# A change to a kernel

A Trainium2 kernel in Tile for eight cores. Each change is traced through the code before it is run; then its result is given, and at the end why.

## The inputs

From the reference program:

~~~python
kernel_name = 'mk_audio_tower_d1_tok_audfeat512_r4_81dd2d'
~~~

The reference program's inputs, by name, type and shape, before any split over the cores:

~~~text
x: bfloat16 [32, 125, 24]
L0_tok_W: bfloat16 [128, 120]
L0_tok_b: bfloat16 [128]
L0_tok_gamma: bfloat16 [128]
L0_tok_beta: bfloat16 [128]
L0_attn_Wq: bfloat16 [128, 128]
L0_attn_bq: bfloat16 [128]
L0_attn_Wk: bfloat16 [128, 128]
L0_attn_bk: bfloat16 [128]
L0_attn_Wv: bfloat16 [128, 128]
L0_attn_bv: bfloat16 [128]
L0_attn_Wo: bfloat16 [128, 128]
L0_attn_bo: bfloat16 [128]
L0_ffn_gate_w: bfloat16 [16, 128]
L0_ffn_re_w1: bfloat16 [16, 128, 512]
L0_ffn_re_b1: bfloat16 [16, 512]
L0_ffn_re_w2: bfloat16 [16, 512, 128]
L0_ffn_re_b2: bfloat16 [16, 128]
L0_ffn_se_w1: bfloat16 [2, 128, 512]
L0_ffn_se_b1: bfloat16 [2, 512]
L0_ffn_se_w2: bfloat16 [2, 512, 128]
L0_ffn_se_b2: bfloat16 [2, 128]
~~~

## The kernel

This version passes the check below.

~~~python
import contextlib
import ml_dtypes
import numpy as np
import concourse.bass as bass
import concourse.tile as tile
from concourse import mybir
BF = mybir.dt.bfloat16
F32 = mybir.dt.float32
ACTF = mybir.ActivationFunctionType
OP = mybir.AluOpType
AX = mybir.AxisListType
T, NB, NT, H, F, E, SH = 121, 4, 484, 128, 512, 16, 2
PN = 2 * T
NE = E + SH
ALL8 = [list(range(8))]
def input_shard_spec():
    return {"x": (("core_a", "core_b", "hbm"), None, None)}
def _consts():
    p = np.arange(128)
    ident = np.eye(128, dtype=np.float32)
    cols = np.zeros((128, 8), np.float32)
    cols[:, 0] = (p // 16) % 2 == 0
    cols[:, 1] = (p // 16) % 2 == 1
    cols[:, 2] = -(p % 32 == 16).astype(np.float32)
    cols[:, 3] = -(p % 32 == 0).astype(np.float32)
    cols[:, 4] = p == 127
    cols[:, 5] = -0.5 * (p != 127)
    a = np.concatenate([ident, cols], 1).astype(ml_dtypes.bfloat16)
    blk = (p[:, None] // 16 == p[None, :] // 16).astype(np.float32)
    cen = ident - 1.0 / 128
    cen0 = cen.copy()
    cen0[:, 127] = 0.0
    mean = np.full((128, 128), 1.0 / 128, np.float32)
    b = np.concatenate([blk, cen, cen0, mean], 1).astype(ml_dtypes.bfloat16)
    return a, b
def kernel(tc, ins, outs):
    nc = tc.nc
    V, S, G, PE = nc.vector, nc.scalar, nc.gpsimd, nc.tensor
    out = outs[0]
    ca_np, cb_np = _consts()
    ca_d = nc.inline_tensor(ca_np, name="ca_tab")
    cb_d = nc.inline_tensor(cb_np, name="cb_tab")
    ET = mybir.EngineType
    with contextlib.ExitStack() as st:
        st.enter_context(tc.manual_schedule(engines={ET.PE, ET.Activation, ET.DVE, ET.SP}))
        cp = st.enter_context(tc.sbuf_pool(name="const", bufs=1))
        wp = st.enter_context(tc.sbuf_pool(name="weights", bufs=1))
        fr = cp.tile([T, NB, 120], BF, name="fr")
        nc.sync.dma_start(out=fr[:], in_=bass.AP(ins["x"][:, :, :].tensor, 0, [[24, T], [3000, NB], [1, 120]]))
        ca = cp.tile([128, 136], BF, name="ca")
        nc.scalar.dma_start(out=ca[:], in_=ca_d[:, :])
        idb = ca[:, 0:128]
        wc = cp.tile([128, 120], BF, name="wc")
        nc.sync.dma_start(out=wc[:], in_=ins["L0_tok_W"][:, :])
        vecs = cp.tile([128, 8], BF, name="vecs")
        def ldvec(eng, i, k):
            eng.dma_start(out=vecs[:, i : i + 1], in_=ins[k][:].rearrange("(p o) -> p o", o=1))
        ldvec(nc.scalar, 0, "L0_tok_b")
        S.preload_act_table_set("natural_log_exp_and_others")
        for i, k in enumerate(("L0_tok_gamma", "L0_tok_beta", "L0_attn_bq", "L0_attn_bk", "L0_attn_bv", "L0_attn_bo")):
            ldvec(G, i + 1, k)
        cb = cp.tile([128, 512], BF, name="cb")
        nc.sync.dma_start(out=cb[:], in_=cb_d[:, :])
        blk, cen, cen0, onem = (cb[:, 128 * i : 128 * i + 128] for i in range(4))
        wa = cp.tile([128, 4, 128], BF, name="wa")
        for i, k in enumerate("qkvo"):
            nc.sync.dma_start(out=wa[:, i, :], in_=ins["L0_attn_W" + k][:, :])
        gw = cp.tile([16, 128], BF, name="gw")
        nc.sync.dma_start(out=gw[:], in_=ins["L0_ffn_gate_w"][:, :])
        w1 = wp.tile([128, NE, F], BF, name="w1")
        w1b = wp.tile([127, NE, F], BF, name="w1b")
        w1p = wp.tile([128, NE, F], BF, name="w1p")
        w2 = wp.tile([128, NE, 4, H], BF, name="w2")
        groups = [("se", 0, 2, 0), ("re", 0, 4, 2), ("re", 4, 8, 6), ("re", 8, 12, 10), ("re", 12, 16, 14)]
        b2 = cp.tile([128, 128], BF, name="b2")
        V.memset(b2[:], 0.0)
        def load_group(pre, lo, hi, s):
            n = hi - lo
            s1 = ins[f"L0_ffn_{pre}_w1"][lo:hi]
            nc.sync.dma_start(out=w1[:, s : s + n, :], in_=s1.rearrange("e p f -> p e f"))
            nc.sync.dma_start(
                out=w1b[:, s : s + n, :],
                in_=bass.AP(s1.tensor, lo * H * F + 127 * F, [[0, 127], [H * F, n], [1, F]]),
            )
            nc.sync.dma_start(out=w1p[127:128, s : s + n, :], in_=ins[f"L0_ffn_{pre}_b1"][lo:hi, :].rearrange("(o e) f -> o e f", o=1))
            nc.sync.dma_start(
                out=w2[:, s : s + n, :, :],
                in_=ins[f"L0_ffn_{pre}_w2"][lo:hi].rearrange("e (p c) h -> p e c h", c=4),
            )
        load_group(*groups[0])
        eps = cp.tile([128, 2], F32, name="eps")
        V.memset(eps[:, 0:1], 1e-5)
        V.memset(eps[:, 1:2], 1e-6)
        eps5, eps6 = eps[:, 0:1], eps[:, 1:2]
        zrow = cp.tile([1, 512], BF, name="zrow")
        V.memset(zrow[:], 0.0)
        PT = cp.tile([128, NB, 8, 128], BF, name="PT")
        V.memset(PT[:, :, :, T:128], 0.0)
        NM = cp.tile([T, NB, 256], BF, name="NM")
        V.memset(NM[:], 0.0)
        vaug = cp.tile([T, NB, 8, 17], BF, name="vaug")
        V.memset(vaug[:], 1.0)
        W18 = cp.tile([T, 4, 128], BF, name="W18")
        V.memset(W18[:], 0.0)
        V.memset(W18[:, :, 16:18], 0.5)
        gbuf = [cp.tile([128, 4, 492], BF, name=f"gb{i}") for i in range(3)]
        for g in gbuf:
            V.memset(g[:, :, NT:492], 0.0)
        wTs = cp.tile([128, 4, 128], BF, name="wTs")
        V.memset(wTs[:], 0.0)
        res = cp.tile([128, 2, 2 * H], BF, name="res")
        V.memset(res[:], 0.0)
        p2 = st.enter_context(tc.psum_pool(name="psL2", bufs=2))
        pa = st.enter_context(tc.psum_pool(name="psA", bufs=2))
        ps = contextlib.ExitStack()
        pb = ps.enter_context(tc.psum_pool(name="psB", bufs=2))
        pc = ps.enter_context(tc.psum_pool(name="psC", bufs=2))
        def mm(o, l, r, start=True, stop=True):
            PE.matmul(o, l, r, start=start, stop=stop)
        hv = [slice(PN * i, PN * i + PN) for i in range(2)]
        h = cp.tile([128, NT], F32, name="h")
        st6 = cp.tile([128, 2, 6], F32, name="st6")
        fT = cp.tile([120, NB, T], BF, name="fT")
        wcT = cp.tile([120, 128], BF, name="wcT")
        vf = cp.tile([128, 8], F32, name="vf")
        cf = cp.tile([128, 8], F32, name="cf")
        idf = cp.tile([128, 128], F32, name="idf")
        me, mo, ce, co, e127, lsc = (cf[:, i : i + 1] for i in range(6))
        cg_, cbe_, bq_, bk_, _, bo_ = (vf[:, i : i + 1] for i in range(1, 7))
        fps = [pb.tile([128, 2, 128], BF, tag="s", name="fps") for q in range(2)]
        wps = pc.tile([128, 128], BF, tag="n", name="wps")
        for b in range(2):
            PE.transpose(fps[0][0:120, b, 0:T], fr[:, b, :], idb[0:T, 0:T])
        PE.transpose(wps[0:120, :], wc[:], idb)
        for b in range(2):
            PE.transpose(fps[1][0:120, b, 0:T], fr[:, 2 + b, :], idb[0:T, 0:T])
        V.tensor_copy(fT[:, 0:2, :], fps[0][0:120, :, 0:T])
        V.tensor_copy(wcT[:], wps[0:120, :])
        V.tensor_copy(fT[:, 2:4, :], fps[1][0:120, :, 0:T])
        V.tensor_copy(vf[:, 0:1], vecs[:, 0:1])
        V.tensor_copy(cf[:], ca[:, 128:136])
        V.tensor_copy(idf[:], idb)
        for q in range(2):
            hps = pa.tile([128, PN], F32, tag="m", name="hps")
            mm(hps[:], wcT[:], fT[:, 2 * q : 2 * q + 2, :].rearrange("p b t -> p (b t)"))
            S.activation(h[:, hv[q]], hps[:], ACTF.Relu, bias=vf[:, 0:1])
            V.bn_stats(st6[:, q, :], h[:, hv[q]])
        stall = cp.tile([128, 8, 12], F32, name="stall")
        with tc.collective(replica_groups=ALL8, shared_outs=[stall[:]], sems=1) as cc:
            (recv,) = cc.sems
            inc = cc.remote_dma_broadcast_einops(stall[:], st6[:].rearrange("p q s -> p (q s)"), remote_sem=recv, repeat="R p f -> S p R f")
            cc.wait_inc(recv, inc, acquire=[stall[:]])
        wT = cp.tile([128, 4, 128], BF, name="wT")
        wTps = pc.tile([128, 4, 128], BF, tag="n", name="wTps")
        for i in range(4):
            PE.transpose(wTps[:, i, :], wa[:, i, :], idb)
        S.activation(wT[:], wTps[:], ACTF.Copy)
        gwf = cp.tile([16, 128], F32, name="gwf")
        gm = cp.tile([16, 2], F32, name="gm")
        V.tensor_copy(vf[:, 1:7], vecs[:, 1:7])
        V.tensor_reduce(gm[:, 0:1], gw[:], AX.X, OP.add)
        V.tensor_scalar(gm[:, 1:2], gm[:, 0:1], 1.0 / 128, None, OP.mult)
        V.tensor_scalar(gwf[:], gw[:], gm[:, 1:2], None, OP.subtract)
        gps = pb.tile([128, 16], F32, tag="s", name="gps")
        PE.transpose(gps[:], gwf[:], idf[0:16, 0:16])
        bops = pb.tile([128, 1], F32, tag="s", name="bops")
        mm(bops[:], wT[:, 3, :], vecs[:, 5:6])
        gwT = cp.tile([128, 16], F32, name="gwT")
        bop = cp.tile([128, 1], F32, name="bop")
        mv = cp.tile([128, 2], F32, name="mv")
        V.bn_aggr(mv[:], stall[:].rearrange("p r s -> p (r s)"))
        AB = cp.tile([128, 8], F32, name="AB")
        S.activation(AB[:, 2:3], mv[:, 1:2], ACTF.Ln, bias=eps5)
        S.activation(AB[:, 3:4], AB[:, 2:3], ACTF.Exp, scale=-0.5)
        V.tensor_copy(w1[0:1, 2, 0:1], mv[0:1, 0:1])
        for g in groups[1:]:
            load_group(*g)
        nc.sync.dma_start(out=b2[0:16, :], in_=ins["L0_ffn_re_b2"][:, :])
        nc.sync.dma_start(out=b2[16:18, :], in_=ins["L0_ffn_se_b2"][:, :])
        V.tensor_tensor(AB[:, 0:1], AB[:, 3:4], cg_, OP.mult)
        V.scalar_tensor_tensor(AB[:, 1:2], mv[:, 0:1], AB[:, 0:1], cbe_, OP.mult, OP.subtract)
        yb = cp.tile([128, NT], BF, name="yb")
        aT = cp.tile([128, NT], BF, name="aT")
        for p in range(2):
            V.tensor_scalar(yb[:, hv[p]], h[:, hv[p]], AB[:, 0:1], AB[:, 1:2], OP.mult, OP.subtract)
        def norm(srcs, nm, row127):
            ycs, sqs, y0s, vps, lvs, rss = [], [], [], [], [], []
            for i, src in enumerate(srcs):
                yc = pb.tile([128, PN], F32, tag="s", name="yc")
                mm(yc[:], cen, src)
                ycs.append(yc)
            for i, src in enumerate(srcs):
                sq = cp.tile([128, PN], BF, name=f"sq{nm}{i}")
                S.activation(sq[:], ycs[i][:], ACTF.Square)
                sqs.append(sq)
                if row127:
                    y0 = pb.tile([128, PN], F32, tag="s", name="y0")
                    mm(y0[:], cen0, src)
                    y0s.append(y0)
                else:
                    y0s.append(ycs[i])
            for i in range(len(srcs)):
                vp = pc.tile([128, PN], F32, tag="n", name="vp")
                mm(vp[:], onem, sqs[i][:])
                lv = cp.tile([128, PN], F32, name=f"lv{nm}{i}")
                rs = cp.tile([128, PN], F32, name=f"rs{nm}{i}")
                S.activation(lv[:], vp[:], ACTF.Ln, bias=eps5)
                S.activation(rs[:], lv[:], ACTF.Exp, scale=lsc if row127 else -0.5)
                rss.append(rs)
            return y0s, rss
        y0s, rss = norm([yb[:, hv[p]] for p in range(2)], "a", False)
        V.tensor_copy(gwT[:], gps[:])
        V.tensor_tensor(bop[:], bops[:], bo_, OP.add)
        V.tensor_tensor(AB[:, 4:5], bop[:], AB[:, 1:2], OP.subtract)
        for s in range(SH):
            V.tensor_tensor(w1p[0:127, s, :], w1[0:127, s, :], w1b[:, s, :], OP.subtract)
        for p in range(2):
            V.tensor_tensor(aT[:, hv[p]], y0s[p][:], rss[p][:], OP.mult)
        yres = cp.tile([128, NT], F32, name="yres")
        kT = cp.tile([128, NT], BF, name="kT")
        qT = cp.tile([128, NT], BF, name="qT")
        ks = cp.tile([128, NT], F32, name="ks")
        kr = cp.tile([128, NT], BF, name="kr")
        qh = cp.tile([128, NT], BF, name="qh")
        km = [cp.tile([128, NT], BF, name=f"km{i}") for i in range(2)]
        qm = [cp.tile([128, NT], BF, name=f"qm{i}") for i in range(2)]
        qa = [cp.tile([128, NT], BF, name=f"qa{i}") for i in range(2)]
        otok = cp.tile([T, NB, 128], BF, name="otok")
        orec = cp.tile([T, NB, 8], F32, name="orec")
        oT = cp.tile([128, NT], BF, name="oT")
        h2 = cp.tile([128, NT], F32, name="h2")
        h2b = cp.tile([128, NT], BF, name="h2b")
        xT = cp.tile([128, NT], BF, name="xT")
        lgs = cp.tile([16, NT], F32, name="lgs")
        qps, ksps, vps = [], [], []
        for p in range(2):
            kps = pa.tile([128, PN], F32, tag="m", name="kps")
            mm(kps[:], wT[:, 1, :], aT[:, hv[p]])
            V.tensor_scalar(kT[:, hv[p]], kps[:], bk_, 0.0, OP.add, OP.max)
            qps.append(pb.tile([128, PN], F32, tag="s", name="qps"))
            mm(qps[p][:], wT[:, 0, :], aT[:, hv[p]])
            S.activation(qT[:, hv[p]], qps[p][:], ACTF.Relu, bias=bq_)
        for p in range(2):
            ksps = pc.tile([128, PN], F32, tag="n", name="ksps")
            mm(ksps[:], blk, kT[:, hv[p]])
            S.activation(ks[:, hv[p]], ksps[:], ACTF.Ln, bias=eps6)
            S.activation(kr[:, hv[p]], ks[:, hv[p]], ACTF.Exp, scale=-1.0)
        for p in range(2):
            vps.append(pa.tile([128, 2, 128], F32, tag="m", name="vps"))
            for b in range(2):
                mm(vps[p][0:T, b, :], aT[:, (2 * p + b) * T : (2 * p + b + 1) * T], wT[:, 2, :])
        for p in range(2):
            S.activation(vaug[:, 2 * p : 2 * p + 2, :, 0:16], vps[p][0:T, :, :].rearrange("p b (h d) -> p b h d", d=16), ACTF.Copy)
        for i, (m, cc_) in enumerate(((me, ce), (mo, co))):
            V.tensor_scalar(km[i][:], kT[:], m, cc_, OP.mult, OP.add)
        for p in range(2):
            V.tensor_tensor(qh[:, hv[p]], qT[:, hv[p]], kr[:, hv[p]], OP.mult)
            for i, m in enumerate((me, mo)):
                V.tensor_scalar(qm[i][:, hv[p]], qh[:, hv[p]], m, None, OP.mult)
        S.activation(yres[:], h[:], ACTF.Identity, bias=AB[:, 4:5], scale=AB[:, 0:1])
        def scores(p, g):
            sp = pb.tile([128, 2, 2, 128], F32, tag="s", name="sp")
            r = slice(32 * g, 32 * g + 32)
            for par in range(2):
                for b in range(2):
                    c = slice((2 * p + b) * T, (2 * p + b + 1) * T)
                    PE.matmul(sp[0:T, b, par, 0:T], qm[par][r, c], kT[r, c], start=True, stop=True, tile_position=(32 * g, 0))
            V.tensor_reduce(NM[:, 2 * p : 2 * p + 2, 32 * g + 16 : 32 * g + 129 : 112], sp[0:T, :, :, 0:T], AX.X, OP.max)
        def addmax(p):
            nmps = pa.tile([128, 2, 2, 128], BF, tag="m", name="nmps")
            for par in range(2):
                for b in range(2):
                    PE.transpose(nmps[:, par, b, 0:T], NM[:, 2 * p + b, par * 128 : par * 128 + 128], idb[0:T, 0:T])
            for par in range(2):
                V.tensor_tensor(
                    qa[par][:, hv[p]].rearrange("p (b t) -> p b t", b=2),
                    nmps[:, par, :, 0:T],
                    qm[par][:, hv[p]].rearrange("p (b t) -> p b t", b=2),
                    OP.add,
                )
        def probs(p, g):
            sp = p2.tile([128, 2, 2, 128], F32, tag="l2", name="sp2")
            r = slice(32 * g, 32 * g + 32)
            for par in range(2):
                for b in range(2):
                    c = slice((2 * p + b) * T, (2 * p + b + 1) * T)
                    PE.matmul(sp[0:T, b, par, 0:T], km[par][r, c], qa[par][r, c], start=True, stop=True, tile_position=(32 * g, 0))
            S.activation(PT[0:T, 2 * p : 2 * p + 2, 2 * g : 2 * g + 2, 0:T], sp[0:T, :, :, 0:T], ACTF.Exp)
        ops = [None, None]
        def pv(p, g):
            if g == 0:
                ops[p] = pc.tile([128, 2, 8, 17], F32, tag="n", name="ops")
            for hh in (2 * g, 2 * g + 1):
                for b in range(2):
                    mm(ops[p][:, b, hh, :], PT[0:T, 2 * p + b, hh, :], vaug[:, 2 * p + b, hh, :])
        def attnout(p):
            c = hv[p]
            bs = slice(2 * p, 2 * p + 2)
            V.reciprocal(orec[:, bs, :], ops[p][0:T, :, :, 16])
            V.tensor_tensor(
                otok[:, bs, :].rearrange("p b (h d) -> p b h d", d=16),
                ops[p][0:T, :, :, 0:16],
                orec[:, bs, :].unsqueeze(3).to_broadcast([T, 2, 8, 16]),
                OP.mult,
            )
            otps = pa.tile([128, 2, 128], BF, tag="m", name="otps")
            for b in range(2):
                PE.transpose(otps[:, b, 0:T], otok[:, 2 * p + b, :], idb[0:T, 0:T])
            V.tensor_copy(oT[:, c].rearrange("c (b t) -> c b t", b=2), otps[:, :, 0:T])
            wops = pa.tile([128, PN], F32, tag="m", name="wops")
            mm(wops[:], wT[:, 3, :], oT[:, c])
            V.tensor_tensor(h2b[:, c], wops[:], yres[:, c], OP.add)
            V.tensor_tensor(h2[:, c], wops[:], yres[:, c], OP.add)
        def jv(t, p):
            return t[:, hv[p]].rearrange("c (q j) -> c j q", j=2)
        lgps = [None, None]
        def ln2(p):
            c = hv[p]
            (y0,), (rs,) = norm([h2b[:, c]], f"b{p}", True)
            V.scalar_tensor_tensor(
                xT[:, c].rearrange("c (j q) -> c q j", j=2),
                y0[:].rearrange("c (q j) -> c q j", j=2),
                e127,
                rs[:].rearrange("c (q j) -> c q j", j=2),
                OP.add,
                OP.mult,
            )
            lgps[p] = pa.tile([16, PN], F32, tag="m", name="lgp")
            mm(lgps[p][:], gwT[:], h2[:, c])
            V.tensor_tensor(lgs[:, c], lgps[p][:], rs[0:16, :], OP.mult)
        for g in range(4):
            scores(0, g)
        scores(1, 0)
        addmax(0)
        for g in range(1, 4):
            scores(1, g)
            probs(0, g - 1)
        probs(0, 3)
        V.tensor_scalar(w2[:, 0:2, :, :], w2[:, 0:2, :, :], 0.5, None, OP.mult)
        for g in range(4):
            pv(0, g)
        addmax(1)
        probs(1, 0)
        probs(1, 1)
        attnout(0)
        probs(1, 2)
        probs(1, 3)
        for g in range(4):
            pv(1, g)
        attnout(1)
        ln2(0)
        ln2(1)
        acc0 = p2.tile([128, 4, 128], F32, tag="l2", name="acc0")
        mm(acc0[:].rearrange("p j h -> p (j h)"), zrow[:, 0:128], zrow[:], True, False)
        for p in range(2):
            for j in range(2):
                mm(acc0[0:T, 2 * p + j, :], jv(h2, p)[:, j, :], idf[:], False, False)
        S.preload_act_table_set("gelu_and_others")
        for s in range(SH, NE):
            G.tensor_tensor(w1p[0:127, s, :], w1[0:127, s, :], w1b[:, s, :], OP.subtract)
        ps.close()
        p1 = st.enter_context(tc.psum_pool(name="psL1", bufs=2))
        lg = cp.tile([T, 4, 16], F32, name="lg")
        t8 = cp.tile([T, 4, 8], F32, name="t8")
        z = cp.tile([T, 4, 16], F32, name="z")
        msk = cp.tile([T, 4, 16], F32, name="msk")
        th = cp.tile([T, 4, 16], F32, name="th")
        den = cp.tile([T, 4, 16], F32, name="den")
        ex = cp.tile([T, 4, 16], F32, name="ex")
        sm = cp.tile([T, 4], F32, name="sm")
        wg = cp.tile([T, 4, 16], F32, name="wg")
        def bc(ap):
            return ap.to_broadcast([T, 4, 16])
        def gate0():
            lps = pa.tile([128, 4, 16], F32, tag="m", name="lps")
            for p in range(2):
                for j in range(2):
                    PE.transpose(lps[0:T, 2 * p + j, :], jv(lgs, p)[:, j, :], idf[0:16, 0:16])
            V.tensor_copy(lg[:], lps[0:T, :, :])
            for j in range(4):
                V.max(t8[:, j, :], lg[:, j, :])
            V.tensor_tensor(z[:], lg[:], bc(t8[:, :, 0:1]), OP.subtract)
            V.tensor_tensor(msk[:], lg[:], bc(t8[:, :, 3:4]), OP.is_ge)
        def gate_exp():
            S.activation(th[:], z[:], ACTF.Tanh, scale=0.5)
        def gate_exp2():
            V.tensor_scalar(den[:], th[:], -1.0, 1.0, OP.mult, OP.add)
            V.reciprocal(den[:], den[:])
            V.scalar_tensor_tensor(ex[:], th[:], 1.0, den[:], OP.add, OP.mult)
        def gate1():
            gate_exp2()
            V.tensor_reduce(sm[:], ex[:], AX.X, OP.add)
            V.reciprocal(sm[:], sm[:])
            V.scalar_tensor_tensor(z[:], ex[:], -1.0, bc(sm[:].unsqueeze(2)), OP.add, OP.mult)
        def gate2():
            gate_exp2()
            V.tensor_tensor(ex[:], ex[:], msk[:], OP.mult)
            V.tensor_reduce(sm[:], ex[:], AX.X, OP.add)
            V.reciprocal(sm[:], sm[:])
            V.tensor_tensor(wg[:], ex[:], bc(sm[:].unsqueeze(2)), OP.mult)
            V.tensor_copy(W18[:, :, 0:16], wg[:])
            w18ps = pa.tile([128, 4, 128], BF, tag="m", name="w18ps")
            for j in range(4):
                PE.transpose(w18ps[:, j, 0:T], W18[:, j, :], idb[0:T, 0:T])
            V.tensor_copy(wTs[:, :, 0:T], w18ps[:, :, 0:T])
        acc = cp.tile([T, 4, 128], F32, name="acc")
        allr = [cp.tile([128, 8, 2 * H], BF, name=f"allr{p}") for p in range(2)]
        ov = out[:, :, :].rearrange("a t h -> (a t h)").rearrange("(r q p f) -> q p r f", r=8, q=2, p=T)
        units = [(s, None) for s in range(NE - 2)] + [(s, p) for p in range(2) for s in (NE - 2, NE - 1)]
        def l1(u):
            s, p = units[u]
            gb = gbuf[u % 3]
            w1v = w1p[:, s, :].rearrange("k (p c) -> k c p", c=4)
            if p is None:
                for hf in range(2):
                    lp = p1.tile([128, 2, 512], F32, tag="l1", name="lp")
                    for c2 in range(2):
                        mm(lp[:, c2, 0:NT], w1v[:, 2 * hf + c2, :], xT[:])
                    S.activation(gb[:, 2 * hf : 2 * hf + 2, 0:NT], lp[:, :, 0:NT], ACTF.Gelu)
            else:
                lp = p1.tile([128, 4, 256], F32, tag="l1", name="lp")
                for c in range(4):
                    mm(lp[:, c, 0:PN], w1v[:, c, :], xT[:, hv[p]])
                S.activation(gb[:, :, hv[p]], lp[:, :, 0:PN], ACTF.Gelu)
        def l2(u, o, js, first, last):
            s = units[u][0]
            gb = gbuf[u % 3]
            for j in js:
                for c in range(4):
                    mm(o[:, j, :], gb[:, c, j * T : j * T + 128], w2[:, s, c, :], first and c == 0, last and c == 3)
        def finish(p):
            with tc.collective(replica_groups=ALL8, shared_outs=[allr[p][:]], sems=1) as cc:
                (recv,) = cc.sems
                inc = cc.remote_dma_broadcast_einops(allr[p][:], res[:, p, :], remote_sem=recv, repeat="R p f -> S p R f")
                cc.wait_inc(recv, inc, acquire=[allr[p][:]])
            if p == 0:
                nc.sync.dma_start(out=ov[p], in_=allr[p][0:T, :, :])
            else:
                nc.sync.dma_start(out=ov[p][:, 0:4, :], in_=allr[p][0:T, 0:4, :])
                nc.scalar.dma_start(out=ov[p][:, 4:8, :], in_=allr[p][0:T, 4:8, :])
        gate0()
        l1(0)
        gate_exp()
        gate1()
        for u, (s, p) in enumerate(units):
            if u + 1 < len(units):
                l1(u + 1)
            if u == 0:
                gate_exp()
                l2(u, acc0, range(4), False, False)
                gate2()
            elif u == 1:
                for j in range(4):
                    l2(u, acc0, [j], False, False)
                    mm(acc0[:, j, :], wTs[:, j, :], b2[:], False, j == 3)
                V.tensor_copy(acc[:], acc0[0:T, :, :])
            else:
                js = range(4) if p is None else range(2 * p, 2 * p + 2)
                o = p2.tile([128, 4, 128], F32, tag="l2", name="o")
                l2(u, o, js, True, True)
                e = s - 2
                for j in js:
                    dst = acc[:, j, :] if s < NE - 1 else res[0:T, j // 2, (j % 2) * H : (j % 2) * H + H]
                    V.scalar_tensor_tensor(dst, o[0:T, j, :], wg[:, j, e : e + 1], acc[:, j, :], OP.mult, OP.add)
                if s == NE - 1:
                    finish(p)
~~~

## The check

Each version is built for the chip and then run in the instruction-level simulator with its race detector on. The run must end, and the outputs must be finite and agree with the reference within bounds. A version can fail by a data race, a semaphore race, a deadlock, NaN or inf, wrong values, a read of memory that it has not written, or a refusal by the build. The simulator fills memory that was never written with NaN and refuses most reads of bytes that still belong to an earlier tile. Tile gives a tile its slot at its first write; tiles of one tag take their slots in the order in which the code first writes them, while other ready work may be reordered; a deadlock over slots is found when the kernel is built.

## Change 1, to the kernel above

~~~diff
--- before.py
+++ after.py
@@ -87,7 +87,6 @@
                 out=w2[:, s : s + n, :, :],
                 in_=ins[f"L0_ffn_{pre}_w2"][lo:hi].rearrange("e (p c) h -> p e c h", c=4),
             )
-        load_group(*groups[0])
         eps = cp.tile([128, 2], F32, name="eps")
         V.memset(eps[:, 0:1], 1e-5)
         V.memset(eps[:, 1:2], 1e-6)
@@ -145,11 +144,16 @@
             mm(hps[:], wcT[:], fT[:, 2 * q : 2 * q + 2, :].rearrange("p b t -> p (b t)"))
             S.activation(h[:, hv[q]], hps[:], ACTF.Relu, bias=vf[:, 0:1])
             V.bn_stats(st6[:, q, :], h[:, hv[q]])
+        V.tensor_copy(w1[0:1, 0, 0:1], st6[0:1, 1, 0:1])
         stall = cp.tile([128, 8, 12], F32, name="stall")
         with tc.collective(replica_groups=ALL8, shared_outs=[stall[:]], sems=1) as cc:
             (recv,) = cc.sems
             inc = cc.remote_dma_broadcast_einops(stall[:], st6[:].rearrange("p q s -> p (q s)"), remote_sem=recv, repeat="R p f -> S p R f")
             cc.wait_inc(recv, inc, acquire=[stall[:]])
+        for g in groups:
+            load_group(*g)
+        nc.sync.dma_start(out=b2[0:16, :], in_=ins["L0_ffn_re_b2"][:, :])
+        nc.sync.dma_start(out=b2[16:18, :], in_=ins["L0_ffn_se_b2"][:, :])
         wT = cp.tile([128, 4, 128], BF, name="wT")
         wTps = pc.tile([128, 4, 128], BF, tag="n", name="wTps")
         for i in range(4):
@@ -163,35 +167,32 @@
         V.tensor_scalar(gwf[:], gw[:], gm[:, 1:2], None, OP.subtract)
         gps = pb.tile([128, 16], F32, tag="s", name="gps")
         PE.transpose(gps[:], gwf[:], idf[0:16, 0:16])
-        bops = pb.tile([128, 1], F32, tag="s", name="bops")
-        mm(bops[:], wT[:, 3, :], vecs[:, 5:6])
+        bops = pb.tile([128, 2], F32, tag="s", name="bops")
+        mm(bops[:, 0:1], wT[:, 3, :], vecs[:, 5:6])
+        mm(bops[:, 1:2], cen, vecs[:, 2:3])
         gwT = cp.tile([128, 16], F32, name="gwT")
-        bop = cp.tile([128, 1], F32, name="bop")
+        bop = cp.tile([128, 2], F32, name="bop")
+        ceng = cp.tile([128, 128], BF, name="ceng")
+        V.tensor_scalar(ceng[:], cen, cg_, None, OP.mult)
         mv = cp.tile([128, 2], F32, name="mv")
         V.bn_aggr(mv[:], stall[:].rearrange("p r s -> p (r s)"))
         AB = cp.tile([128, 8], F32, name="AB")
         S.activation(AB[:, 2:3], mv[:, 1:2], ACTF.Ln, bias=eps5)
         S.activation(AB[:, 3:4], AB[:, 2:3], ACTF.Exp, scale=-0.5)
-        V.tensor_copy(w1[0:1, 2, 0:1], mv[0:1, 0:1])
-        for g in groups[1:]:
-            load_group(*g)
-        nc.sync.dma_start(out=b2[0:16, :], in_=ins["L0_ffn_re_b2"][:, :])
-        nc.sync.dma_start(out=b2[16:18, :], in_=ins["L0_ffn_se_b2"][:, :])
-        V.tensor_tensor(AB[:, 0:1], AB[:, 3:4], cg_, OP.mult)
-        V.scalar_tensor_tensor(AB[:, 1:2], mv[:, 0:1], AB[:, 0:1], cbe_, OP.mult, OP.subtract)
+        V.tensor_copy(bop[:, 1:2], bops[:, 1:2])
         yb = cp.tile([128, NT], BF, name="yb")
         aT = cp.tile([128, NT], BF, name="aT")
         for p in range(2):
-            V.tensor_scalar(yb[:, hv[p]], h[:, hv[p]], AB[:, 0:1], AB[:, 1:2], OP.mult, OP.subtract)
-        def norm(srcs, nm, row127):
+            V.tensor_scalar(yb[:, hv[p]], h[:, hv[p]], mv[:, 0:1], AB[:, 3:4], OP.subtract, OP.mult)
+        def norm(srcs, nm, row127, lhs, bias):
             ycs, sqs, y0s, vps, lvs, rss = [], [], [], [], [], []
             for i, src in enumerate(srcs):
                 yc = pb.tile([128, PN], F32, tag="s", name="yc")
-                mm(yc[:], cen, src)
+                mm(yc[:], lhs, src)
                 ycs.append(yc)
             for i, src in enumerate(srcs):
                 sq = cp.tile([128, PN], BF, name=f"sq{nm}{i}")
-                S.activation(sq[:], ycs[i][:], ACTF.Square)
+                S.activation(sq[:], ycs[i][:], ACTF.Square, **bias)
                 sqs.append(sq)
                 if row127:
                     y0 = pb.tile([128, PN], F32, tag="s", name="y0")
@@ -208,14 +209,14 @@
                 S.activation(rs[:], lv[:], ACTF.Exp, scale=lsc if row127 else -0.5)
                 rss.append(rs)
             return y0s, rss
-        y0s, rss = norm([yb[:, hv[p]] for p in range(2)], "a", False)
+        y0s, rss = norm([yb[:, hv[p]] for p in range(2)], "a", False, ceng[:], dict(bias=bop[:, 1:2]))
         V.tensor_copy(gwT[:], gps[:])
-        V.tensor_tensor(bop[:], bops[:], bo_, OP.add)
-        V.tensor_tensor(AB[:, 4:5], bop[:], AB[:, 1:2], OP.subtract)
-        for s in range(SH):
-            V.tensor_tensor(w1p[0:127, s, :], w1[0:127, s, :], w1b[:, s, :], OP.subtract)
-        for p in range(2):
-            V.tensor_tensor(aT[:, hv[p]], y0s[p][:], rss[p][:], OP.mult)
+        V.tensor_tensor(bop[:, 0:1], bops[:, 0:1], bo_, OP.add)
+        V.tensor_tensor(AB[:, 0:1], AB[:, 3:4], cg_, OP.mult)
+        V.scalar_tensor_tensor(AB[:, 1:2], mv[:, 0:1], AB[:, 0:1], cbe_, OP.mult, OP.subtract)
+        V.tensor_tensor(AB[:, 4:5], bop[:, 0:1], AB[:, 1:2], OP.subtract)
+        for p in range(2):
+            V.scalar_tensor_tensor(aT[:, hv[p]], y0s[p][:], bop[:, 1:2], rss[p][:], OP.add, OP.mult)
         yres = cp.tile([128, NT], F32, name="yres")
         kT = cp.tile([128, NT], BF, name="kT")
         qT = cp.tile([128, NT], BF, name="qT")
@@ -239,10 +240,10 @@
             V.tensor_scalar(kT[:, hv[p]], kps[:], bk_, 0.0, OP.add, OP.max)
             qps.append(pb.tile([128, PN], F32, tag="s", name="qps"))
             mm(qps[p][:], wT[:, 0, :], aT[:, hv[p]])
-            S.activation(qT[:, hv[p]], qps[p][:], ACTF.Relu, bias=bq_)
         for p in range(2):
             ksps = pc.tile([128, PN], F32, tag="n", name="ksps")
             mm(ksps[:], blk, kT[:, hv[p]])
+            S.activation(qT[:, hv[p]], qps[p][:], ACTF.Relu, bias=bq_)
             S.activation(ks[:, hv[p]], ksps[:], ACTF.Ln, bias=eps6)
             S.activation(kr[:, hv[p]], ks[:, hv[p]], ACTF.Exp, scale=-1.0)
         for p in range(2):
@@ -259,18 +260,21 @@
                 V.tensor_scalar(qm[i][:, hv[p]], qh[:, hv[p]], m, None, OP.mult)
         S.activation(yres[:], h[:], ACTF.Identity, bias=AB[:, 4:5], scale=AB[:, 0:1])
         def scores(p, g):
-            sp = pb.tile([128, 2, 2, 128], F32, tag="s", name="sp")
+            sp = (pc if g % 2 else pb).tile([128, 2, 2, 128], F32, tag="n" if g % 2 else "s", name="sp")
             r = slice(32 * g, 32 * g + 32)
             for par in range(2):
                 for b in range(2):
                     c = slice((2 * p + b) * T, (2 * p + b + 1) * T)
                     PE.matmul(sp[0:T, b, par, 0:T], qm[par][r, c], kT[r, c], start=True, stop=True, tile_position=(32 * g, 0))
             V.tensor_reduce(NM[:, 2 * p : 2 * p + 2, 32 * g + 16 : 32 * g + 129 : 112], sp[0:T, :, :, 0:T], AX.X, OP.max)
-        def addmax(p):
-            nmps = pa.tile([128, 2, 2, 128], BF, tag="m", name="nmps")
+        nmp = [None, None]
+        def tmax(p):
+            nmp[p] = nmps = pa.tile([128, 2, 2, 128], BF, tag="m", name="nmps")
             for par in range(2):
                 for b in range(2):
                     PE.transpose(nmps[:, par, b, 0:T], NM[:, 2 * p + b, par * 128 : par * 128 + 128], idb[0:T, 0:T])
+        def addmax(p):
+            nmps = nmp[p]
             for par in range(2):
                 V.tensor_tensor(
                     qa[par][:, hv[p]].rearrange("p (b t) -> p b t", b=2),
@@ -293,8 +297,7 @@
             for hh in (2 * g, 2 * g + 1):
                 for b in range(2):
                     mm(ops[p][:, b, hh, :], PT[0:T, 2 * p + b, hh, :], vaug[:, 2 * p + b, hh, :])
-        def attnout(p):
-            c = hv[p]
+        def ao1(p):
             bs = slice(2 * p, 2 * p + 2)
             V.reciprocal(orec[:, bs, :], ops[p][0:T, :, :, 16])
             V.tensor_tensor(
@@ -303,60 +306,88 @@
                 orec[:, bs, :].unsqueeze(3).to_broadcast([T, 2, 8, 16]),
                 OP.mult,
             )
+        def ao2(p):
             otps = pa.tile([128, 2, 128], BF, tag="m", name="otps")
             for b in range(2):
                 PE.transpose(otps[:, b, 0:T], otok[:, 2 * p + b, :], idb[0:T, 0:T])
-            V.tensor_copy(oT[:, c].rearrange("c (b t) -> c b t", b=2), otps[:, :, 0:T])
+            V.tensor_copy(oT[:, hv[p]].rearrange("c (b t) -> c b t", b=2), otps[:, :, 0:T])
+        def ao3(p):
+            c = hv[p]
             wops = pa.tile([128, PN], F32, tag="m", name="wops")
             mm(wops[:], wT[:, 3, :], oT[:, c])
             V.tensor_tensor(h2b[:, c], wops[:], yres[:, c], OP.add)
             V.tensor_tensor(h2[:, c], wops[:], yres[:, c], OP.add)
         def jv(t, p):
             return t[:, hv[p]].rearrange("c (q j) -> c j q", j=2)
-        lgps = [None, None]
-        def ln2(p):
-            c = hv[p]
-            (y0,), (rs,) = norm([h2b[:, c]], f"b{p}", True)
+        ln = [None, None]
+        def ln2a(p):
+            yc = pb.tile([128, PN], F32, tag="s", name="yc")
+            mm(yc[:], cen, h2b[:, hv[p]])
+            sq = cp.tile([128, PN], BF, name=f"sqb{p}")
+            S.activation(sq[:], yc[:], ACTF.Square)
+            y0 = pb.tile([128, PN], F32, tag="s", name="y0")
+            mm(y0[:], cen0, h2b[:, hv[p]])
+            vp = pc.tile([128, PN], F32, tag="n", name="vp")
+            mm(vp[:], onem, sq[:])
+            lv = cp.tile([128, PN], F32, name=f"lvb{p}")
+            rs = cp.tile([128, PN], F32, name=f"rsb{p}")
+            S.activation(lv[:], vp[:], ACTF.Ln, bias=eps5)
+            S.activation(rs[:], lv[:], ACTF.Exp, scale=lsc)
+            ln[p] = [y0, rs]
+        def ln2b(p):
+            y0, rs = ln[p]
             V.scalar_tensor_tensor(
-                xT[:, c].rearrange("c (j q) -> c q j", j=2),
+                xT[:, hv[p]].rearrange("c (j q) -> c q j", j=2),
                 y0[:].rearrange("c (q j) -> c q j", j=2),
                 e127,
                 rs[:].rearrange("c (q j) -> c q j", j=2),
                 OP.add,
                 OP.mult,
             )
+        lgps = [None, None]
+        def logits(p):
             lgps[p] = pa.tile([16, PN], F32, tag="m", name="lgp")
-            mm(lgps[p][:], gwT[:], h2[:, c])
-            V.tensor_tensor(lgs[:, c], lgps[p][:], rs[0:16, :], OP.mult)
+            mm(lgps[p][:], gwT[:], h2[:, hv[p]])
+        def logits2(p):
+            V.tensor_tensor(lgs[:, hv[p]], lgps[p][:], ln[p][1][0:16, :], OP.mult)
         for g in range(4):
             scores(0, g)
         scores(1, 0)
+        tmax(0)
         addmax(0)
         for g in range(1, 4):
             scores(1, g)
             probs(0, g - 1)
         probs(0, 3)
-        V.tensor_scalar(w2[:, 0:2, :, :], w2[:, 0:2, :, :], 0.5, None, OP.mult)
-        for g in range(4):
-            pv(0, g)
+        pv(0, 0)
+        pv(0, 1)
+        tmax(1)
         addmax(1)
         probs(1, 0)
+        pv(0, 2)
+        pv(0, 3)
+        ao1(0)
         probs(1, 1)
-        attnout(0)
+        ao2(0)
         probs(1, 2)
+        ao3(0)
         probs(1, 3)
         for g in range(4):
             pv(1, g)
-        attnout(1)
-        ln2(0)
-        ln2(1)
-        acc0 = p2.tile([128, 4, 128], F32, tag="l2", name="acc0")
-        mm(acc0[:].rearrange("p j h -> p (j h)"), zrow[:, 0:128], zrow[:], True, False)
-        for p in range(2):
-            for j in range(2):
-                mm(acc0[0:T, 2 * p + j, :], jv(h2, p)[:, j, :], idf[:], False, False)
+        ao1(1)
+        ln2a(0)
+        ao2(1)
+        logits(0)
+        ao3(1)
+        ln2b(0)
+        logits2(0)
+        V.tensor_scalar(w2[:, 0:2, :, :], w2[:, 0:2, :, :], 0.5, None, OP.mult)
+        ln2a(1)
         S.preload_act_table_set("gelu_and_others")
-        for s in range(SH, NE):
+        logits(1)
+        ln2b(1)
+        logits2(1)
+        for s in range(NE):
             G.tensor_tensor(w1p[0:127, s, :], w1[0:127, s, :], w1b[:, s, :], OP.subtract)
         ps.close()
         p1 = st.enter_context(tc.psum_pool(name="psL1", bufs=2))
@@ -399,6 +430,7 @@
             V.reciprocal(sm[:], sm[:])
             V.tensor_tensor(wg[:], ex[:], bc(sm[:].unsqueeze(2)), OP.mult)
             V.tensor_copy(W18[:, :, 0:16], wg[:])
+        def gate3():
             w18ps = pa.tile([128, 4, 128], BF, tag="m", name="w18ps")
             for j in range(4):
                 PE.transpose(w18ps[:, j, 0:T], W18[:, j, :], idb[0:T, 0:T])
@@ -407,7 +439,7 @@
         allr = [cp.tile([128, 8, 2 * H], BF, name=f"allr{p}") for p in range(2)]
         ov = out[:, :, :].rearrange("a t h -> (a t h)").rearrange("(r q p f) -> q p r f", r=8, q=2, p=T)
         units = [(s, None) for s in range(NE - 2)] + [(s, p) for p in range(2) for s in (NE - 2, NE - 1)]
-        def l1(u):
+        def l1(u, mid=None):
             s, p = units[u]
             gb = gbuf[u % 3]
             w1v = w1p[:, s, :].rearrange("k (p c) -> k c p", c=4)
@@ -416,6 +448,8 @@
                     lp = p1.tile([128, 2, 512], F32, tag="l1", name="lp")
                     for c2 in range(2):
                         mm(lp[:, c2, 0:NT], w1v[:, 2 * hf + c2, :], xT[:])
+                    if mid and hf:
+                        mid()
                     S.activation(gb[:, 2 * hf : 2 * hf + 2, 0:NT], lp[:, :, 0:NT], ACTF.Gelu)
             else:
                 lp = p1.tile([128, 4, 256], F32, tag="l1", name="lp")
@@ -438,29 +472,34 @@
             else:
                 nc.sync.dma_start(out=ov[p][:, 0:4, :], in_=allr[p][0:T, 0:4, :])
                 nc.scalar.dma_start(out=ov[p][:, 4:8, :], in_=allr[p][0:T, 4:8, :])
+        acc0 = p2.tile([128, 4, 128], F32, tag="l2", name="acc0")
+        l1(0, gate_exp)
         gate0()
-        l1(0)
-        gate_exp()
+        mm(acc0[:].rearrange("p j h -> p (j h)"), zrow[:, 0:128], zrow[:], True, False)
+        for p in range(2):
+            for j in range(2):
+                mm(acc0[0:T, 2 * p + j, :], jv(h2, p)[:, j, :], idf[:], False, False)
         gate1()
         for u, (s, p) in enumerate(units):
             if u + 1 < len(units):
-                l1(u + 1)
-            if u == 0:
-                gate_exp()
+                l1(u + 1, gate_exp if u == 0 else None)
+            if u < 2:
                 l2(u, acc0, range(4), False, False)
-                gate2()
-            elif u == 1:
+                if u == 0:
+                    gate2()
+                continue
+            js = range(4) if p is None else range(2 * p, 2 * p + 2)
+            o = p2.tile([128, 4, 128], F32, tag="l2", name="o")
+            if u == 2:
+                gate3()
+            l2(u, o, js, True, True)
+            if u == 2:
                 for j in range(4):
-                    l2(u, acc0, [j], False, False)
                     mm(acc0[:, j, :], wTs[:, j, :], b2[:], False, j == 3)
                 V.tensor_copy(acc[:], acc0[0:T, :, :])
-            else:
-                js = range(4) if p is None else range(2 * p, 2 * p + 2)
-                o = p2.tile([128, 4, 128], F32, tag="l2", name="o")
-                l2(u, o, js, True, True)
-                e = s - 2
-                for j in js:
-                    dst = acc[:, j, :] if s < NE - 1 else res[0:T, j // 2, (j % 2) * H : (j % 2) * H + H]
-                    V.scalar_tensor_tensor(dst, o[0:T, j, :], wg[:, j, e : e + 1], acc[:, j, :], OP.mult, OP.add)
-                if s == NE - 1:
-                    finish(p)
+            e = s - 2
+            for j in js:
+                dst = acc[:, j, :] if s < NE - 1 else res[0:T, j // 2, (j % 2) * H : (j % 2) * H + H]
+                V.scalar_tensor_tensor(dst, o[0:T, j, :], wg[:, j, e : e + 1], acc[:, j, :], OP.mult, OP.add)
+            if s == NE - 1:
+                finish(p)
~~~

### Trace

1. Hunks in order.
 - `load_group(*groups[0])` leaves its early place.
 - A marker copy `w1[0:1, 0, 0:1]` from `st6` is added; all five groups and both `b2` loads follow the first collective.
 - `bops` and `bop` grow to two columns; `ceng` is new; the affine `yb` becomes a plain normalisation.
 - `norm` takes `lhs` and `bias`; `aT` adds `bop[:, 1:2]`; the `AB` columns move after `norm`; the two `w1p` subtracts on V go.
 - The `qT` Relu moves into the `ksps` loop.
 - `scores` alternates between tags "s" and "n"; `addmax` splits into `tmax` and `addmax`.
 - `attnout` becomes `ao1` to `ao3`, `ln2` becomes `ln2a`, `ln2b`, `logits`, `logits2`; their calls interleave, and G now subtracts for all 18 experts.
 - `gate3` is cut from `gate2`; `l1` gains `mid`; the opening of `acc0` and the unit loop are reordered, with `b2` applied at u == 2.

2. Weight loads. `V.tensor_copy(w1[0:1, 0, 0:1], st6[0:1, 1, 0:1])` writes a byte range that group 0's DMA into `w1[:, 0:2, :]` overwrites, so that DMA waits for V, and the later SP loads are issued behind it. `st6[:, 1, :]` is written by `bn_stats` at q = 1 one line earlier. `b2` is zeroed by V near the top, ahead of its two row loads. Row 127 of `w1p` comes by DMA and rows 0 to 126 from G, which are disjoint partitions. G's three operands lie in SBUF and start at partition 0, so the operands are legal. Closed.

3. Algebra of the first norm. Is `ceng` the right matrix? The skill page on TensorE states `lhsT.T @ rhs`; `ceng[k, m] = cen[k, m] * gamma[k]`, so `yc` is the centred gamma times the normalised value. `mm(bops[:, 1:2], cen, vecs[:, 2:3])` uses column 2, which the loader filled with `L0_tok_beta` (i = 1, column 2). So `yc + bop[:, 1:2]` is the centred value, used both in Square's bias and in `aT`. `cg_` is `vf[:, 1:2]`, copied before `ceng`. `AB[:, 4:5]` becomes bo' + beta − mean·AB0, as `yres` needs. The values agree.

4. Two starts in one bank. `bops[:, 0:1]` is written with start, then `bops[:, 1:2]` with start. The Trainium skill's PSUM page says that such a matmul clears written-bits over the bank but not data, and nothing accumulates on column 0 afterwards. Both columns survive.

5. Could tag "s" lock up at the start of `norm`? First writes go fps0, fps1, gps, bops, yc0, yc1, qps0, qps1. yc0 needs gps released by `V.tensor_copy(gwT[:], gps[:])`, and yc1 needs bops released by the `bop[:, 0:1]` add. On V both stand after `yb` and before `aT`; neither reads yc. Thus V reaches them without PE's help, and no cycle forms.

6. Tag "n": wps, wTps, vp0, vp1, ksps0, ksps1, sp(0,1), sp(0,3), sp(1,1), sp(1,3), ops0, ops1, vp, vp. Each sp is 2·2·128·4 = 2048 bytes, one bank. sp(1,1) waits for the reduce of sp(0,1); ops0 waits for the reduce of sp(1,1); vp of `ln2a(0)` waits for `ao1(0)`. All of these stand earlier on V. Each sp has one row tile, and a slot is reused only after its reduce. Tag "s" carries sp(0,0), sp(0,2), sp(1,0), sp(1,2) on the same pattern. Closed for the middle trips and the last.

7. Tag "m" in the attention tail: nmps0, nmps1, otps0, wops0, otps1, lgp0, wops1, lgp1, then lps and w18ps. lgp0 waits for the two `h2` adds of `ao3(0)`; wops1 waits for the `oT` copy of `ao2(1)`; lgp1 waits at worst for `logits2(0)`. V's order is oT copy 1, h2b and h2 of half 1, xT of half 0, lgs of half 0, so each release precedes its waiter. In `ln2a(1)`, y0 waits for `ln2b(0)`, which needs `rs` of half 0 from ScalarE, issued ahead of the second Square. No loop.

8. `acc0` and tag "l2". The tile call comes early but the first write is `mm(acc0..., zrow...)`, after all eight sp2 tiles. It takes one slot and u = 2's `o` takes the other; u = 3's `o` waits for `V.tensor_copy(acc[:], acc0[0:T, :, :])`, which u = 2 issues. The start is only on the zero row, so the later matmuls accumulate. `wTs` is filled in `gate3` at u = 2 before the `b2` matmuls read it. Closed.

9. Unit loop and `gbuf`: iteration 0 emits l1(1), l2(0); iteration 1 l1(2), l2(1); iteration 2 l1(3), l2(2). l1(3) reuses `gbuf[0]`, read by l2(0) two trips earlier. The buffers hold.

10. The `mid` callback. `l1(0, gate_exp)` runs unit 0, where p is None, with hf = 0 and 1. At hf = 1, `if mid and hf: mid()` calls `gate_exp`, which emits `S.activation(th[:], z[:], ACTF.Tanh, scale=0.5)`. Who wrote `z` by then? `z = cp.tile([T, 4, 16], F32, name="z")` only declares it. Its writers are `V.tensor_tensor(z[:], lg[:], bc(t8[:, :, 0:1]), OP.subtract)` in `gate0` and the `scalar_tensor_tensor` in `gate1`.

11. The call order in the changed file is `acc0 = p2.tile(...)`, `l1(0, gate_exp)`, `gate0()`, the `acc0` matmuls, `gate1()`. The kept line `gate0()` now stands after the call that fires `gate_exp`; formerly it stood before `l1(0)`. Does anything earlier write `z`? No memset touches it, and the name is declared once, under its own tag in a one-buffer pool. So the first Tanh, in program order, reads 4·16 floats on 121 partitions that nothing has written. Dependencies follow program order, so `gate0`'s write becomes a write after that read and cannot supply it. ScalarE is also in the manually ordered set, which leaves no room to move the Tanh.

12. The second call, `l1(1, gate_exp)` in iteration 0, comes after `gate1`, so its `z` is written; only the first is bad. Its `th` nevertheless feeds `gate_exp2` within `gate1`, then `ex`, `sm` and the second `z`, so NaN fill would spread into the gate weights if execution went on.

13. Weighing. Slots, banks, algebra and weight loads hold where traced. The read of `z` ahead of any write is certain on every schedule and is met at that instruction, before NaN could reach an output. The forecast is a read of never-written memory; NaN downstream is the second possibility.

Verdict before the run: it reads memory that it has not written, or goes out of bounds (chance of passing: 3 in 100).

### Result

The version read memory that it had not written, or went out of bounds.

~~~text
concourse.bass_interp.WorkerFailure: Worker process crashed during simulation: 1 (exit code 1), 2 (exit code 1), 3 (exit code 1), 4 (exit code 1), 5 (exit code 1), 6 (exit code 1), 7 (exit code 1), 8 (exit code 1)
Worker 1 raised RuntimeError: Attempt to read data for sbuf tensor z_564 (id: 80) accessed memory that's uninitialized
(The other workers' errors are in this exception's `raised`, and on stderr.)
~~~

## Trying a fix

Steps 10 and 11 found this fault. The message's sbuf tensor `z_564` is the tile `z`, read by the Tanh that `l1(0, gate_exp)` emits before `gate0()` writes it. A repair must put `gate0()` first; the second callback already follows `gate1()`.

~~~diff
--- before.py
+++ after.py
@@ -474,6 +474,6 @@
                 nc.scalar.dma_start(out=ov[p][:, 4:8, :], in_=allr[p][0:T, 4:8, :])
         acc0 = p2.tile([128, 4, 128], F32, tag="l2", name="acc0")
+        gate0()
         l1(0, gate_exp)
-        gate0()
         mm(acc0[:].rearrange("p j h -> p (j h)"), zrow[:, 0:128], zrow[:], True, False)
         for p in range(2):
~~~

The subtract in `gate0` now precedes the first Tanh, which stays between the two Gelu halves as the change wants. No new wait cycle appears: `lps` needs only `logits2(0)` to free its slot, its transposes need `lgs`, and none of that needs unit 0's Gelu. The `acc0` matmuls, `gate1` and the callback of unit 1 keep their order. What remains is a fault that the early stop hid, such as numerical drift from `ceng` in BF16 altering the top four experts. Chance of passing: 88 in 100.

The patched version passed the check.

The pass confirms the order of writer and reader in the simulator; the patched version was not run on a chip. The patch cures the fault. "A repair must put `gate0()` first" is too strong: `l1(0)`, `gate0()`, `gate_exp()` would also write `z` before the Tanh, untested here. The patch gives up issuing unit 0's `l1` matmuls ahead of the gate's transposes, which wait for `lgs`.

## Why change 1 failed

The code's order decides this: a read takes its value only from a write earlier in program order, and a later write becomes a write after that read. A tile call writes nothing. In the passing kernel the order `gate0()`, `l1(0)`, `gate_exp()` protected these lines.

A chip would be harmed too (not run): by the code, a Tanh of leftover bytes reaches the weights `wg`.

The trace in hindsight. Steps 10 and 11 decided it, and step 12 recounts correctly. The tile order in steps 5 to 8 also recounts, 2048 bytes per score tile included. In step 5 the words "without PE's help" hold only for PE's `yc` matmuls, since V first waits for PE's earlier writes of `bops` and `gps`. The patched version keeps the failing version's marker copy, slot order and weight loads and passed, which settles those doubts for the simulator. No second fault showed.

To carry over. When a change passes a function as a callback into another routine, expand the call where it fires and check that every buffer it reads has a writer earlier in program order.
